# A change to a kernel

A Trainium2 kernel in raw Bass. Each change is traced through the code before it is run; then its result is given, and at the end why.

## The inputs

From the reference program:

~~~python
kernel_name = 'mk_lm_tower_d1_tok_ids512_r4_48e948'
~~~

The reference program's inputs, by name, type and shape:

~~~text
x: int32 [16, 512]
L0_tok_emb_table: float32 [16, 89]
L0_tok_proj_w: float32 [528, 39]
L0_tok_proj_b: float32 [39]
L0_attn_W_qkv: float32 [128, 384]
L0_attn_b_qkv: float32 [384]
L0_attn_W_out: float32 [128, 128]
L0_attn_b_out: float32 [128]
L0_ffn_router_w: float32 [128, 8]
L0_ffn_router_b: float32 [8]
L0_ffn_Wi: float32 [8, 128, 512]
L0_ffn_Wh: float32 [8, 128, 512]
L0_ffn_b: float32 [8, 512]
L0_ffn_Wo: float32 [8, 128, 128]
L0_ffn_bo: float32 [8, 128]
~~~

## The kernel

This version passes the check below. Parts that the changes do not touch are left out, as marked.

~~~python
import concourse.bass as bass
from collections import namedtuple
from concourse import mybir
from contextlib import ExitStack
def lm_tower_kernel(nc, x_ids, frame_ids, emb_table, proj_w, proj_b, w_qkv, b_qkv, w_out, b_out,
                    router_w, router_b, wi, wh, b_lstm, wo, bo,
                    dft, vocab_col, vocab_rows, frame_rows, ident_dram, head_ones, band, parity, expert_m8, out):
    f32, f16, bf16, i32 = mybir.dt.float32, mybir.dt.float16, mybir.dt.bfloat16, mybir.dt.int32
    u16 = mybir.dt.uint16
    ALU = mybir.AluOpType
    ACT = mybir.ActivationFunctionType
    X = mybir.AxisListType.X
    P = 128
    STEPS, SEQ = x_ids.shape
    VOCAB, D_EMB = 16, 89
    D = w_out.shape[0]
    D_ENC = D - D_EMB
    NFFT, NFREQ = dft.shape[0], dft.shape[2]
    NFR = SEQ // NFFT + 1
    HEADS, DH = 8, 16
    NW = 64
    TF = SEQ - NW
    CH = TF // NW
    PAD = 8
    QB = 16
    KB = QB + 2 * PAD
    NBLK = TF // QB
    HB = NBLK // 2
    E = wi.shape[0]
    K = 2
    TILES = SEQ // P
    EPS = 1e-5
    W_SCALE, V_SCALE = 2.0 ** 6, 2.0 ** 8
    UNSCALE = 1.0 / (W_SCALE * V_SCALE)
    I, F, G, O = 0, 1, 2, 3
    ORDER = (I, G, F, O)
    HI, LO = 0, 1
    NG = 4
    Q_SCALE = 2.0 ** 4
    SP_AT = dict(ids=-16, qbd=-3, vz=1, rows=25, wrow=28)
    PE_AT = dict(emb=-10, xT=-6, qkv=-5, summary=-2, window=0, feature=6, values=12, proj=15, projT=16, x2T=19,
                 logits=21, maskT=25)
    ACT_AT = dict(h=-10, xT=-6, qkv=-5, split=-4, summary=0, window=3, pr_hi=7, feature=8, proj=15, x2T=19,
                  choice=21, maskT=25)
    DVE_AT = dict(onehot=-14, moments=-9, xn=-8, pw=-4, q_lo=-4, kv_lo=-3, v_win=-2, w_max=-1, s_max=1, s_sub=2, w_sum=3,
                  w_out=4, s_sum=5, s_norm=6, f_max=7, p_lo=8, p_T=9, f_sum=10, f_part=10, attn=13,
                  moments2=16, xn2=17, x_lo=20, choice1=21, choice2=21, weights=22)
    EARLY = 16
    LAG = 16
    MASKS_AT = 26
    YT_AT, YBACK_AT, YADD_AT = 5, 6, 7
    WT0 = 64
    XM_AT = 30
    ENC0 = 32
    ctx = ExitStack()
    with ctx:
        def sb(name, shape, dt=f32):
            return ctx.enter_context(nc.sbuf_tensor(name, shape, dt))
        def pb(name, shape, dt=f32):
            return ctx.enter_context(nc.psum_tensor(name, shape, dt))
        def sem(name):
            return ctx.enter_context(nc.semaphore(name))
        wi_sb = sb("wi_sb", [P, E, 2, 4 * P], f16)
        wh_sb = sb("wh_sb", [P, E, 4 * P])
        wo_sb = sb("wo_sb", [P, E, P])
        bias_sb = sb("bias_sb", [P, E, 4])
        C = sb("C", [P, E, K * SEQ])
        H = sb("H", [P, E, K * SEQ])
        Cx = sb("Cx", [P, K * SEQ])
        Hx = sb("Hx", [P, K * SEQ])
        tmp = sb("tmp", [P, 6, K * SEQ])
# ... lines 72 to 74 left out
        h2 = sb("h2", [P, 2, TILES, D])
        roww = sb("roww", [P, 2, SEQ])
        z32 = sb("z32", [P, SEQ])
# ... lines 78 to 107 left out
        yT_sb = attn[:, :]
# ... lines 109 to 115 left out
        ident = sb("ident", [P, P])
        identb = sb("identb", [P, P], bf16)
# ... lines 118 to 126 left out
        yp = pb("yp", [P, SEQ])
        FB = pb("FB", [P, SEQ])
        FA = pb("FA", [P, 2, SEQ])
        Place = namedtuple("Place", "rows table h_sb stats mv veps rstd xn xnT qT kw kf vw vf prod ids ew red red2 red3 oW diag diag16 vwin pr prT vwj vp vp16 khl wred attn x32 lg m4 mkw mk_sel mk_swap mw mrow wT qz pr16 prT16 FA FB")
        def place(FA, FB, rows, table, h_sb, stats, mv, veps, rstd, xn, xnT, qT, kw, kf, vw, vf, prod, ew, red, red2, red3, oW,
                  diag, vwin, pr, wred, attn, m4):
            pair16 = lambda ap, n: ap.bitcast(f16).rearrange("p (n v) -> p n v", n=n, v=2)
# ... lines 134 to 169 left out
        wi_st = stage[:, 0:4, :]
        def gate_at(gate, e):
            return {I: e % 2, G: 2 + e % 2, F: 4, O: 5}[gate]
        TANH_C = gate_at(F, 0)
        NBJ = STEPS * NFR
# ... lines 175 to 177 left out
        VH, GP = VOCAB // 2, 64
# ... lines 179 to 189 left out
        SC = 384
        NSC = VH * NBJ // SC
        sq = [tmp[0:NP2, 0:2, b * SEQ:b * SEQ + SC] for b in range(2)]
        enc_dram = nc.dram_tensor("enc_scratch", (NBJ, D_ENC), f32, kind="Internal").ap()
        mask_dram = nc.dram_tensor("mask_scratch", (STEPS, K * E, SEQ), f16, kind="Internal").ap()
        mw_dram = nc.dram_tensor("mw_scratch", (STEPS, E, SEQ), f32, kind="Internal").ap()
# ... lines 196 to 231 left out
        s_tanh = sem("s_tanh")
# ... lines 233 to 235 left out
        s_tc = sem("s_tc")
        s_h = sem("s_h")
        s_row_in = [sem("s_row_in0"), sem("s_row_in1")]
        s_z = sem("s_z")
        s_wohalf = sem("s_wohalf")
        s_y = sem("s_y")
        s_yT = sem("s_yT")
        s_yback = sem("s_yback")
        s_yadd = sem("s_yadd")
        s_out = sem("s_out")
# ... lines 246 to 249 left out
        S = {n: sem("f_" + n) for n in names.split()}
        def is_zero(b):
            return isinstance(b, int) and b == 0
        def is_one(b):
            return isinstance(b, int) and b == 1
        def run_front(front, t, s):
            if s == -1:
                front(t, 0)
                if t - LAG >= -EARLY:
                    front(t - LAG, 1)
                return
            if s == 0 and t < LAG:
                front(t + NG * E - LAG, 1)
            if 0 < s < STEPS - 1:
                front(t, s + 1)
            if s + 2 < STEPS and t >= NG * E - EARLY:
                front(t - NG * E, s + 2)
        def run_steps(step):
            for s in range(STEPS):
                step(s, s % 2, s == 0, s == STEPS - 1)
        def gates_to(s, e, g):
            if s == 0:
                return e * (NG - 1) + (g + 1 if g < 2 else NG - 1)
            return E * (NG - 1) + ((s - 1) * E + e) * NG + g + 1
        def width(s):
            return SEQ if s in (0, STEPS - 1) else K * SEQ
        def copies_to(s, e):
            n, full = (s - 1) * E + e + 1, (STEPS - 2) * E
            return 16 * (K * min(n, full) + max(0, n - full))
        def row(ap):
            return ap.rearrange("(a n) -> a n", a=1)
        def col(ap):
            return ap.rearrange("(n a) -> n a", a=1)
# ... lines 283 to 292 left out
        def _(sp):
            def load(dst, src, s):
                sp.dma_start(dst, src).then_inc(s, 16)
# ... lines 296 to 314 left out
            def front(t, b):
                B = places[min(b, 1)]
# ... lines 317 to 347 left out
            def sp_ids(b):
                B = places[min(b, 1)]
# ... lines 350 to 361 left out
            def mask_in(s, e):
                if e == 0:
                    sp.wait_ge(S["mout"], (s + 1) * 16)
                if e >= 2 or not is_zero(s):
                    sp.wait_ge(s_xm, s * E + e - 1)
                swapped = (s - 1) * E + e - 1
                if swapped > 0:
                    sp.wait_ge(s_h_swap, swapped)
                    sp.wait_ge(s_c_swap, swapped)
                sp.wait_ge(s_enc_out, 32)
                src = mask_dram[bass.ds(s, 1), :, :].rearrange("a (k e) t -> (a k) e t", k=K)[:, e, :]
                sp.dma_start(masks[:, e % 2, :, :], src.rearrange("(a k) t -> a k t", a=1)
                             .to_broadcast([P, K, SEQ])).then_inc(s_mask_in[e % 2], 16)
            def rows_in(s, e):
                if e == 0:
                    sp.wait_ge(S["wout"], (s + 1) * 16)
                n = s * E + e
                if n >= 2:
                    sp.wait_ge(s_z, n - 1)
                sp.dma_start(roww[:, e % 2, :], mw_dram[s, e:e + 1, :].to_broadcast([P, SEQ])) \
                    .then_inc(s_row_in[e % 2], 16)
            def copy_c(s, e):
                n = (s - 1) * E + e
                sp.wait_ge(s_c, n + 1)
                if n:
                    sp.wait_ge(s_c_swap, n)
                if s == 1:
                    sp.wait_ge(s_fill, 2 * E)
                    sp.wait_ge(S["ybo"], 1)
                    sp.wait_ge(S["wout"], 16)
                for k in range(width(s) // SEQ):
                    sp.dma_start(Cx[:, k * SEQ:(k + 1) * SEQ], C[:, e, (1 - k) * SEQ:(2 - k) * SEQ]).then_inc(s_c_copy, 16)
            def copy_h(s, e):
                n = (s - 1) * E + e
                sp.wait_ge(s_h, n + 1)
                if n:
                    sp.wait_ge(s_h_swap, n)
                if s == 1:
                    sp.wait_ge(s_fill, 2 * E)
                for k in range(width(s) // SEQ):
                    sp.dma_start(Hx[:, k * SEQ:(k + 1) * SEQ], H[:, e, (1 - k) * SEQ:(2 - k) * SEQ]).then_inc(s_h_copy, 16)
            def store(s, par):
                sp.wait_ge(s_yadd, s + 1)
                sp.wait_ge(s_enc_out, 32)
                sp.dma_start(out[bass.ds(s, 1), :, :].rearrange("a (t p) d -> p (a t) d", p=P),
                             h2[:, par, :, :]).then_inc(s_out, 16)
            def step(s, par, first, last):
                for t in range(NG * E):
                    e, g = t // NG, t % NG
                    if t == 9 and not first:
                        store(s - 1, 1 - par)
                    run_front(front, t, s)
                    if g == 0 and e < E - 1 and not first:
                        copy_c(s, e + 1)
                    elif g == 0 and e == E - 1 and not last:
                        copy_c(s + 1, 0)
                    if g == 1 and e < E - 2:
                        mask_in(s, e + 2)
                    if g == 2 and e < E - 2 and not first:
                        copy_h(s, e + 2)
                    elif g == 2 and e >= E - 2 and not last:
                        copy_h(s + 1, e + 2 - E)
                    if t in (MASKS_AT, MASKS_AT + 1) and not last:
                        mask_in(s + 1, t - MASKS_AT)
                    if g == 3 and e < E - 1:
                        rows_in(s, e + 1)
                    elif g == 3 and not last:
                        rows_in(s + 1, 0)
            for t in range(-EARLY, NG * E):
                run_front(front, t, -1)
                if t == PE_AT["values"] + 1:
                    sp.wait_ge(S["O"], 1)
                    load(wh_sb[:, :, :], wh.rearrange("e i n -> i e n"), s_wh_load)
                if t in (MASKS_AT, MASKS_AT + 1):
                    mask_in(0, t - MASKS_AT)
            rows_in(0, 0)
            run_steps(step)
            store(STEPS - 1, (STEPS - 1) % 2)
            sp.wait_ge(s_out, 16 * STEPS)
        @block.tensor
        def _(pe):
            mm = nc.tensor.matmul
            def keep_busy(n):
                for _ in range(n):
                    mm(yp[:, :], zeros[:, 0:P], zeros[:, 0:SEQ], start=True, stop=True)
            zeros = xnT[:, :].bitcast(f16)
            pe.wait_ge(s_warm, 1)
            keep_busy(9)
            pe.wait_ge(s_dft_lo, 1)
            for c in range(NSC):
                if c >= 2:
                    pe.wait_ge(s_sq, 2 * (c - 1))
                pe.wait_ge(s_oh64, 2 * (c + 1))
                for r in range(2):
                    for g in range(2):
                        at = GP if g == 0 else 0
                        for v in (HI, LO):
                            last = mm(gates[0:NP2, c % 2, r * SEQ:r * SEQ + SC], dftz[:, v, r, at:at + NP2],
                                      onehot64[:, g * VH * NBJ + c * SC:g * VH * NBJ + (c + 1) * SC],
                                      start=(g == 0 and v == HI), stop=(g == 1 and v == LO))
# ... lines 462 to 465 left out
            for v in range(VH):
                last = mm(FA[0:D_ENC, 0, 0:NBJ], pw_sb[:, v * D_ENC:(v + 1) * D_ENC], mag[:, v * NBJ:(v + 1) * NBJ],
                          start=(v == 0), stop=(v == VH - 1))
            last.then_inc(s_encT, 1)
            pe.wait_ge(s_const, 16 * len(consts))
            pe.wait_ge(s_encT_sb, 1)
            for (c0, n, at) in ((0, P, 0), (P, NBJ - P, 64)):
                last = nc.tensor.transpose(FA[0:n, 1, at:at + D_ENC], encT[:, c0:c0 + n], ident[0:D_ENC, 0:D_ENC])
            last.then_inc(s_enc, 1)
            def front(t, b):
                B = places[min(b, 1)]
# ... lines 477 to 494 left out
                if t == PE_AT["qkv"]:
# ... lines 496 to 499 left out
                    for j, dst, s in ((0, B.FA[:, 0, :], "qp"), (1, B.FA[:, 1, :], "kp"), (2, B.FB[:, :], "vp")):
                        mm(dst, wqkv_sb[:, j * D:(j + 1) * D], B.xnT[:, :], start=True, stop=True).then_inc(S[s], 1)
                if t == PE_AT["summary"]:
                    pe.wait_ge(S["pw"], b1)
                    pe.wait_ge(S["v"], b1)
                    mm(B.FB[:, :], hones[:, :], B.prod[:, :], start=True, stop=True).then_inc(S["sw"], 1)
                if t == PE_AT["window"]:
                    pe.wait_ge(S["qbd"], 64 * b1)
# ... lines 508 to 519 left out
                if t == PE_AT["feature"]:
                    pe.wait_ge(S["pf"], b1)
                    mm(B.FB[:, 0:TF], hones[:, :], B.prod[:, 0:TF], start=True, stop=True).then_inc(S["sf"], 1)
                if t == PE_AT["values"]:
                    pe.wait_ge(S["prT"], b1)
# ... lines 525 to 530 left out
                if t == PE_AT["proj"]:
                    pe.wait_ge(S["attn"], b1)
                    mm(B.FA[:, 1, :], wout_sb[:, :], B.attn[:, :], start=True, stop=True).then_inc(S["projT"], 1)
                if t == PE_AT["projT"]:
                    pe.wait_ge(S["projS"], b1)
                    for i in range(TILES):
                        last = nc.tensor.transpose(B.FB[:, i * D:(i + 1) * D], B.xnT[:, i * P:(i + 1) * P], ident[:, :])
                    last.then_inc(S["proj"], 1)
                if t == PE_AT["x2T"]:
                    pe.wait_ge(S["xn2"], b1)
                    for i in range(TILES):
                        last = nc.tensor.transpose(B.FB[:, i * P:(i + 1) * P], B.xn[:, i, :], ident[:, :])
                    last.then_inc(S["x2p"], 1)
                if t == PE_AT["logits"]:
                    pe.wait_ge(S["x32"], b1)
                    pe.wait_ge(S["attn"], b1)
                    for i in range(TILES):
                        last = mm(B.FA[:, 1, i * E:(i + 1) * E], B.x32[:, i * P:(i + 1) * P], rw_sb[:, :], start=True, stop=True)
                    last.then_inc(S["lgp"], 1)
                if t == PE_AT["maskT"]:
                    pe.wait_ge(S["mwc"], b1)
                    pe.wait_ge(S["xlo"], b1)
                    for i in range(TILES):
                        last = nc.tensor.transpose(B.FB[0:WT0 + E, i * P:(i + 1) * P], B.mkw[:, i, :], ident[:, :])
                    last.then_inc(S["mwp"], 1)
            def unit_gate(s, e, g, first):
                gate = ORDER[g]
                n = gates_to(s, e, g)
                slot = (n - 1) % 2
                if n > 2:
                    pe.wait_ge(s_tanh, n - 2)
                if g == 0:
                    pe.wait_ge(s_xm, s * E + e + 1)
                    if not first:
                        pe.wait_ge(s_h_swap, s * E + e - E + 1)
                rows_of = slice(gate * P, (gate + 1) * P)
                fed, other = gates[:, slot, 0:SEQ], gates[:, slot, SEQ:2 * SEQ]
                for wpart, vpart in ((HI, HI), (HI, LO), (LO, HI)):
                    last = mm(fed, wi_sb[:, e, wpart, rows_of], xm[:, e % 2, vpart, :],
                              start=(wpart == HI and vpart == HI), stop=(first and wpart == LO))
                if not first:
                    last = mm(fed, wh_sb[:, e, rows_of], H[:, e, 0:SEQ], start=False, stop=True)
                if width(s) > SEQ:
                    last = mm(other, wh_sb[:, e, rows_of], H[:, e, SEQ:2 * SEQ], start=True, stop=True)
                last.then_inc(s_gate, 1)
            def unit_y(s, e):
                pe.wait_ge(s_z, s * E + e + 1)
                mm(yp[:, :], wo_sb[:, e, :], z32[:, :], start=False, stop=(e == E - 1)).then_inc(s_y, 1)
            def y_bias(s):
                pe.wait_ge(S["wT"], s + 1)
                if s:
                    pe.wait_ge(s_yadd, s)
                mm(yp[:, :], bo_sb[WT0:WT0 + E, :], places[min(s, 1)].wT, start=True, stop=False).then_inc(S["ybo"], 1)
            def y_back(s):
                pe.wait_ge(s_yT, s + 1)
                for i in range(TILES):
                    last = nc.tensor.transpose(yp[:, i * P:(i + 1) * P], yT_sb[:, i * P:(i + 1) * P], ident[:, :])
                last.then_inc(s_yback, 1)
            def step(s, par, first, last):
                if s == 1:
                    pe.wait_ge(s_wh, 3)
                for t in range(NG * E):
                    e, g = t // NG, t % NG
                    if not first or ORDER[g] != F:
                        unit_gate(s, e, g, first)
                    if g == 1 and e == 2:
                        y_bias(s)
                        unit_y(s, 0)
                    if g == 0 and e > 2:
                        unit_y(s, e - 2)
                    elif g == 0 and e < 2 and not first:
                        unit_y(s - 1, e - 2 + E)
                    if t == YBACK_AT and not first:
                        y_back(s - 1)
                    run_front(front, t, s)
            pe.wait_ge(s_const, 16 * len(consts))
            pe.wait_ge(s_pad, 1)
            pe.wait_ge(s_prep, 3)
            def busy_ones(n):
                for _ in range(n):
                    mm(yp[:, :], identb[:, :], identb[:, :].rearrange("p (a k) -> p a k", a=1)
                       .to_broadcast([P, TILES, P]), start=True, stop=True)
            BUSY = {PE_AT["emb"]: 14, PE_AT["qkv"]: 3, PE_AT["summary"]: 18, PE_AT["window"]: 19,
                    PE_AT["feature"]: 12, PE_AT["values"]: 3, PE_AT["projT"]: 15, PE_AT["logits"]: 11,
                    PE_AT["maskT"]: 11, PE_AT["emb"] + NG * E: 13}
            busy_ones(5)
            for t in range(-EARLY, NG * E):
                run_front(front, t, -1)
                busy_ones(BUSY.get(t, 0))
            pe.wait_ge(s_wlo, 3)
            pe.wait_ge(s_wohalf, 1)
            run_steps(step)
            unit_y(STEPS - 1, E - 2)
            unit_y(STEPS - 1, E - 1)
            y_back(STEPS - 1)
        @block.scalar
        def _(act):
            A = nc.scalar.activation
            act.dma_start(dft_sb, dft.rearrange("n c f -> n (c f)")).then_inc(s_dft_in, 16)
            act.wait_ge(s_pad, 1)
            A(red[:, 0:1], kf[:, 0:1], ACT.Sqrt)
            act.wait_ge(s_dft_in, 16)
            act.wait_ge(s_dz, 1)
            A(dftz[:, HI, :, GP:NP2], dft_sb.rearrange("n (r f) -> n r f", r=2), ACT.Copy, scale=V_SCALE).then_inc(s_dft_hi, 1)
            for c in range(NSC):
                act.wait_ge(s_dft, 2 * c + 2)
                if c >= 2:
                    act.wait_ge(s_msq, c - 1)
                for r in range(2):
                    A(sq[c % 2][:, r, :], gates[0:NP2, c % 2, r * SEQ:r * SEQ + SC], ACT.Square,
                      scale=1.0 / V_SCALE).then_inc(s_sq, 1)
            act.wait_ge(s_msq, NSC)
            A(mag, mag, ACT.Sqrt).then_inc(s_mag, 1)
            def front(t, b):
                B = places[min(b, 1)]
                b1 = b + 1
                if t == ACT_AT["h"]:
                    act.wait_ge(S["emb"], b1)
                    if b >= 2:
                        act.wait_ge(S["h2"], b)
                    A(B.h_sb[:, :, :].rearrange("p t d -> p (t d)"), B.FA[:, 0, :], ACT.Copy).then_inc(S["hsb"], 1)
                if t == ACT_AT["xT"]:
                    act.wait_ge(S["xnTp"], b1)
                    A(B.xnT[:, :], B.FA[:, 0, :], ACT.Copy).then_inc(S["xnT"], 1)
                if t == ACT_AT["qkv"]:
                    act.wait_ge(s_prep, 3)
                    act.wait_ge(S["qp"], b1)
                    if b >= 2:
                        act.wait_ge(S["S"], b)
                    A(B.qT[:, :], B.FA[:, 0, :], ACT.Identity, bias=bqkv_sb[:, 0:1], scale=DH ** -0.5).then_inc(S["q"], 1)
                    act.wait_ge(S["q"], b1)
                    if b >= 2:
# ... lines 663 to 668 left out
                    A(B.kw[:, :], B.FA[:, 1, 0:NW], ACT.Identity, bias=bqkv_sb[:, 1:2])
                    A(B.kf[:, PAD:PAD + TF], B.FA[:, 1, NW:SEQ], ACT.Identity, bias=bqkv_sb[:, 1:2]).then_inc(S["k"], 1)
                    act.wait_ge(S["vp"], b1)
                    A(B.vw[:, :], B.FB[:, 0:NW], ACT.Identity, bias=bqkv_sb[:, 2:3])
# ... lines 673 to 692 left out
                if t == ACT_AT["proj"]:
                    act.wait_ge(S["projT"], b1)
                    A(B.xnT[:, :], B.FA[:, 1, :], ACT.Identity, bias=bout_sb[:, 0:1]).then_inc(S["projS"], 1)
                if t == ACT_AT["x2T"]:
                    act.wait_ge(S["x2p"], b1)
# ... lines 698 to 711 left out
            def gate_tanh(s, e, g, first):
                gate = ORDER[g]
                n = gates_to(s, e, g)
                act.wait_ge(s_gate, n)
                m = s * E + e
                if gate == F and m >= 1:
                    act.wait_ge(s_h, m)
                elif gate == O and m >= 1:
                    act.wait_ge(s_h, m)
                elif m >= 2:
                    act.wait_ge(s_c, m - 1)
                A(tmp[:, gate_at(gate, e), 0:width(s)], gates[:, (n - 1) % 2, 0:width(s)], ACT.Tanh, bias=bias_sb[:, e, gate:gate + 1],
                  scale=UNSCALE).then_inc(s_tanh, 1)
            def cell_tanh(s, e):
                act.wait_ge(s_c, s * E + e + 1)
                if s == 0 and e:
                    act.wait_ge(s_h, e)
                A(tmp[:, TANH_C, 0:width(s)], C[:, e, 0:width(s)], ACT.Tanh, scale=0.5).then_inc(s_tc, 1)
            def y_out(s):
                act.wait_ge(s_y, (s + 1) * E)
                A(yT_sb, yp[:, :], ACT.Copy).then_inc(s_yT, 1)
            def step(s, par, first, last):
                for t in range(NG * E):
                    e, g = t // NG, t % NG
                    if not first or ORDER[g] != F:
                        gate_tanh(s, e, g, first)
                    if t == YT_AT and not first:
                        y_out(s - 1)
                    if g == 3:
                        cell_tanh(s, e)
                    run_front(front, t, s)
            def split_wi_hi():
                act.wait_ge(s_wi_load, 16)
                v = wi_st.rearrange("p a (b n) -> p (a b) n", b=2)
                for c0, c1, half in ((0, 2, 0.5), (2, 3, 1.0), (3, 4, 0.5)):
                    A(wi_sb[:, :, HI, c0 * P:c1 * P], v[:, :, c0 * P:c1 * P], ACT.Copy,
                      scale=W_SCALE * half).then_inc(s_whi, 1)
            def fill_other(dst, i):
                for e in range(E):
                    A(dst[:, e, SEQ:2 * SEQ], state0[:, i, e:e + 1].to_broadcast([P, SEQ]), ACT.Copy).then_inc(s_fill, 1)
            def scale_wh():
                act.wait_ge(s_wh_load, 16)
                for c0, c1, half in ((0, 2, 0.5), (2, 3, 1.0), (3, 4, 0.5)):
                    A(wh_sb[:, :, c0 * P:c1 * P], wh_sb[:, :, c0 * P:c1 * P], ACT.Copy,
                      scale=W_SCALE * V_SCALE * 0.5 * half).then_inc(s_wh, 1)
            act.wait_ge(s_pw_in, 48)
            act.wait_ge(s_encT, 1)
            A(encT, FA[0:D_ENC, 0, 0:NBJ], ACT.Identity, bias=pbias).then_inc(s_encT_sb, 1)
            act.wait_ge(s_enc, 1)
            A(encA, FA[:, 1, 0:D_ENC], ACT.Copy).then_inc(s_enc_sb, 1)
            A(encB, FA[0:NBJ - P, 1, 64:64 + D_ENC], ACT.Copy).then_inc(s_enc_sb, 1)
            act.wait_ge(s_const, 16 * len(consts))
            for t in range(-EARLY, NG * E):
                run_front(front, t, -1)
                if t == ACT_AT["h"]:
                    split_wi_hi()
                    A(bias_t[:, :, :], bias_sb[:, :, :], ACT.Tanh).then_inc(s_state0, 1)
                if t == ACT_AT["summary"]:
                    act.wait_ge(s_state0, 2)
                    A(state0[:, 1, :], state0[:, 0, :], ACT.Tanh, scale=0.5).then_inc(s_state0, 1)
                if t == ACT_AT["maskT"]:
                    scale_wh()
                if t == ACT_AT["window"]:
                    act.wait_ge(s_wlo, 3)
                    fill_other(C, 0)
                if t == ACT_AT["feature"]:
                    act.wait_ge(s_state0, 4)
                    fill_other(H, 2)
            run_steps(step)
            y_out(STEPS - 1)
        @block.vector
        def _(dve):
            V = nc.vector
            TT, TS, STT = V.tensor_tensor, V.tensor_scalar, V.scalar_tensor_tensor
            V.memset(dftz_flat, 0.0).then_inc(s_dz, 1)
            V.memset(xnT[:, :], 0.0).then_inc(s_warm, 1)
            V.memset(pw_sb[32:GP, :], 0.0).then_inc(s_dz, 1)
            dve.wait_ge(s_stft_in, 32)
            for v0, v1 in ((0, 3), (3, 6), (6, 8)):
                for g in range(2):
                    a, n = g * VH + v0, v1 - v0
                    TT(onehot64[:, a * NBJ:(a + n) * NBJ].rearrange("p (v n) -> p v n", n=NBJ),
                       fid.rearrange("p (a n) -> p a n", a=1).to_broadcast([NFFT, n, NBJ]),
                       vrow[:, a:a + n].rearrange("p (v a) -> p v a", a=1).to_broadcast([NFFT, n, NBJ]),
                       ALU.is_equal).then_inc(s_oh64, 1)
                if v0 == 0:
                    dve.wait_ge(s_dft_hi, 1)
                    STT(out=dftz[:, LO, :, GP:NP2], in0=dft_sb.rearrange("n (r f) -> n r f", r=2), scalar=V_SCALE,
                        in1=dftz[:, HI, :, GP:NP2], op0=ALU.mult, op1=ALU.subtract).then_inc(s_dft_lo, 1)
            for c in range(NSC):
                dve.wait_ge(s_sq, 2 * c + 2)
                TT(mag[:, c * SC:(c + 1) * SC], sq[c % 2][:, 0, :], sq[c % 2][:, 1, :], ALU.add).then_inc(s_msq, 1)
            dve.wait_ge(s_const, 16 * len(consts))
            V.tensor_copy(identb[:, :], ident[:, :]).then_inc(s_prep, 1)
            V.tensor_copy(bandb[:, :], band_sb[:, :]).then_inc(s_prep, 1)
            TS(bqkv_sb[:, 0:1], bqkv_sb[:, 0:1], DH ** -0.5, None, ALU.mult)
# ... lines 808 to 810 left out
            def split_wi_lo():
                v = wi_st.rearrange("p a (b n) -> p (a b) n", b=2)
                for n, (c0, c1, half) in enumerate(((0, 2, 0.5), (2, 3, 1.0), (3, 4, 0.5))):
                    dve.wait_ge(s_whi, n + 1)
                    STT(out=wi_sb[:, :, LO, c0 * P:c1 * P], in0=v[:, :, c0 * P:c1 * P], scalar=W_SCALE * half,
                        in1=wi_sb[:, :, HI, c0 * P:c1 * P], op0=ALU.mult, op1=ALU.subtract).then_inc(s_wlo, 1)
            def wait(name, n):
                dve.wait_ge(S[name], n)
            def norm_stats(stats, src, names):
                for i in range(TILES):
                    last = V.bn_stats(stats[:, i, :], src(i))
                last.then_inc(S[names[0]], 1)
                return last
            def c3(ap, n):
                return ap.rearrange("p (n c) -> p n c", n=n)
            def bc(ap, n, c):
                return ap.rearrange("p (n a) -> p n a", a=1).to_broadcast([P, n, c])
            def front(t, b, q):
                B = places[min(b, 1)]
# ... lines 830 to 835 left out
                if t == DVE_AT["moments"]:
# ... lines 837 to 843 left out
                    wait("bnag", b1)
                    TS(B.veps[:, :], B.mv[:, :, 1], EPS, None, ALU.add).then_inc(S["veps"], 1)
                for at, ready, src, dst in (("xn", "rstd", lambda i: B.h_sb[:, i, :], "xn"),
                                            ("xn2", "rstd2", lambda i: h2[:, q, i, :], "xn2")):
# ... lines 848 to 883 left out
                if t == DVE_AT["w_sum"]:
                    wait("ew", b1)
                    e3 = c3(B.ew[:, :], NW)
                    V.tensor_reduce(B.red[:, :], e3, axis=X, op=ALU.add).then_inc(S["rw"], 1)
                    wait("rw", b1)
                    V.reciprocal(B.red2[:, :], B.red[:, :]).then_inc(S["iw"], 1)
# ... lines 890 to 892 left out
                if t == DVE_AT["w_out"]:
                    wait("ow", b1)
                    p3 = c3(B.prod[:, :], NW)
                    V.tensor_reduce(B.red3[:, :], p3, axis=X, op=ALU.add).then_inc(S["owr"], 1)
                    wait("owr", b1)
                    wait("iw", b1)
# ... lines 899 to 917 left out
                if t == DVE_AT["s_sum"]:
                    wait("eS", b1)
                    V.tensor_reduce(B.wred[:, 1, :], c3(B.pr[:, :], NBLK), axis=X, op=ALU.add).then_inc(S["rS"], 1)
                    wait("rS", b1)
                    V.reciprocal(B.wred[:, 2, :], B.wred[:, 1, :]).then_inc(S["iS"], 1)
# ... lines 923 to 933 left out
                if t == DVE_AT["f_sum"]:
                    wait("ef", b1)
                    e3 = c3(B.ew[:, 0:TF], NW)
                    V.tensor_reduce(B.red[:, :], e3, axis=X, op=ALU.add).then_inc(S["rf"], 1)
                    wait("rf", b1)
                    V.reciprocal(B.red2[:, :], B.red[:, :]).then_inc(S["if_"], 1)
# ... lines 940 to 958 left out
                if t == DVE_AT["moments2"]:
                    wait("proj", b1)
                    if b >= 2:
                        dve.wait_ge(s_out, 16 * (b - 1))
                    TT(h2[:, q, :, :].rearrange("p t d -> p (t d)"), B.FB[:, :],
                       B.h_sb[:, :, :].rearrange("p t d -> p (t d)"), ALU.add).then_inc(S["h2"], 1)
                    wait("h2", b1)
                    norm_stats(B.stats, lambda i: h2[:, q, i, :], ("bnst2",))
                    wait("bnst2", b1)
# ... lines 968 to 971 left out
                    wait("bnag2", b1)
                    TS(B.veps[:, :], B.mv[:, :, 1], EPS, None, ALU.add).then_inc(S["veps2"], 1)
                if t == DVE_AT["x_lo"]:
                    wait("xhi", b1)
# ... lines 976 to 978 left out
                M = lambda i: B.m4[:, i, :]
                Mb = lambda i: B.m4[:, i, :].rearrange("p (t a) -> p t a", a=1).to_broadcast([P, TILES, E])
                e8 = m8_sb[:, :].rearrange("p (a e) -> p a e", a=1).to_broadcast([P, TILES, E])
                if t == DVE_AT["choice1"]:
                    wait("lgp", b1)
                    TT(L, B.FA[:, 1, 0:TILES * E].rearrange("p (t e) -> p t e", e=E),
                       rb_sb[:, :].rearrange("p (a e) -> p a e", a=1).to_broadcast([P, TILES, E]), ALU.add).then_inc(S["lg"], 1)
                    wait("lg", b1)
                    V.tensor_reduce(M(0), L, axis=X, op=ALU.max).then_inc(S["m1"], 1)
# ... lines 988 to 993 left out
                if t == DVE_AT["choice2"]:
                    wait("im1", b1)
                    TT(K1, e8, Mb(1), ALU.is_equal).then_inc(S["k1"], 1)
                    wait("k1", b1)
                    STT(out=L2, in0=K1, scalar=-3.0e38, in1=L, op0=ALU.mult, op1=ALU.add).then_inc(S["l2"], 1)
                    wait("l2", b1)
                    V.tensor_reduce(M(2), L2, axis=X, op=ALU.max).then_inc(S["m2"], 1)
# ... lines 1001 to 1009 left out
                if t == DVE_AT["weights"]:
                    wait("ed", b1)
                    TS(M(7), M(6), 1.0, None, ALU.add).then_inc(S["sd"], 1)
                    wait("sd", b1)
                    V.reciprocal(M(8), M(7)).then_inc(S["w0"], 1)
# ... lines 1015 to 1019 left out
                    TT(IX2, K2, Mb(9), ALU.mult).then_inc(S["wb"], 1)
                    TT(B.mk_sel, K1, K2, ALU.add).then_inc(S["sel"], 1)
                    if b:
                        wait("sw_", b)
# ... lines 1024 to 1031 left out
            def masked_input(s, e, par, xfirst):
                dve.wait_ge(s_mask_in[e % 2], s * (16 * E // 2) + 16 * (e // 2 + 1))
                if e == 0:
                    dve.wait_ge(S["xlo"], s + 1)
                if not xfirst:
                    n = s * E + e - 2
                    dve.wait_ge(s_gate, gates_to(n // E, n % E, NG - 1))
                mv_ = masks[:, e % 2, 0:1, :].to_broadcast([P, 2, SEQ])
                TT(xm[:, e % 2, :, :], xs[:, par, :, :], mv_, ALU.mult).then_inc(s_xm, 1)
            halves = lambda ap: ap.rearrange("p (k t) -> p k t", t=SEQ)
            def swap_h(s, e):
                dve.wait_ge(s_h_copy, copies_to(s, e))
                w = width(s)
                V.copy_predicated(halves(H[:, e, 0:w]), masks[:, e % 2, 1:2, :].to_broadcast([P, w // SEQ, SEQ]).bitcast(u16),
                                  halves(Hx[:, 0:w])).then_inc(s_h_swap, 1)
            def swap_c(s, e):
                dve.wait_ge(s_c_copy, copies_to(s, e))
                w = width(s)
                V.copy_predicated(halves(C[:, e, 0:w]), masks[:, e % 2, 1:2, :].to_broadcast([P, w // SEQ, SEQ]).bitcast(u16),
                                  halves(Cx[:, 0:w])).then_inc(s_c_swap, 1)
            def hidden(s, e):
                dve.wait_ge(s_tc, s * E + e + 1)
                dve.wait_ge(s_tanh, gates_to(s, e, 3))
                w = width(s)
                STT(out=H[:, e, 0:w], in0=tmp[:, gate_at(O, e), 0:w], scalar=1.0, in1=tmp[:, TANH_C, 0:w],
                    op0=ALU.add, op1=ALU.mult).then_inc(s_h, 1)
            def input_part(s, e, first):
                dve.wait_ge(s_tanh, gates_to(s, e, 1))
                at_i, at_g = tmp[:, gate_at(I, e), 0:width(s)], tmp[:, gate_at(G, e), 0:width(s)]
                if first:
                    STT(out=C[:, e, 0:SEQ], in0=at_i, scalar=1.0, in1=at_g,
                        op0=ALU.add, op1=ALU.mult).then_inc(s_c, 1)
                    return
                STT(out=at_i, in0=at_i, scalar=1.0, in1=at_g,
                    op0=ALU.add, op1=ALU.mult).then_inc(s_u, 1)
            def cell(s, e):
                dve.wait_ge(s_tanh, gates_to(s, e, 2))
                dve.wait_ge(s_c_swap, s * E + e - E + 1)
                w = width(s)
                at_f = tmp[:, gate_at(F, e), 0:w]
                STT(out=at_f, in0=at_f, scalar=1.0, in1=C[:, e, 0:w],
                    op0=ALU.add, op1=ALU.mult).then_inc(s_v, 1)
                dve.wait_ge(s_v, s * E + e - E + 1)
                dve.wait_ge(s_u, s * E + e - E + 1)
                STT(out=C[:, e, 0:w], in0=at_f, scalar=0.5, in1=tmp[:, gate_at(I, e), 0:w],
                    op0=ALU.mult, op1=ALU.add).then_inc(s_c, 1)
            def chosen(s, e):
                n = s * E + e
                dve.wait_ge(s_row_in[e % 2], 16 * (s * (E // 2) + e // 2 + 1))
                dve.wait_ge(s_h, n + 1)
                if n:
                    dve.wait_ge(s_y, n)
                TT(z32[:, :], H[:, e, 0:SEQ], roww[:, e % 2, :], ALU.mult).then_inc(s_z, 1)
            def add_y(s, par):
                dve.wait_ge(s_yback, s + 1)
                dve.wait_ge(S["h2"], s + 1)
                flat = h2[:, par, :, :].rearrange("p t d -> p (t d)")
                TT(flat, flat, yp[:, :], ALU.add).then_inc(s_yadd, 1)
            def step(s, par, first, last):
                for t in range(NG * E):
                    e, g = t // NG, t % NG
                    if g == 0 and e:
                        hidden(s, e - 1)
                    elif g == 0 and not first:
                        hidden(s - 1, E - 1)
                    if g == 1 and e < E - 1:
                        masked_input(s, e + 1, par, first and e == 0)
                    if g == 1 and e < E - 1 and not first:
                        swap_h(s, e + 1)
                    if t == XM_AT and not last:
                        masked_input(s + 1, 0, 1 - par, False)
                        swap_h(s + 1, 0)
                    if t == YADD_AT and not first:
                        add_y(s - 1, 1 - par)
                    if g == 3 and e < E - 1 and not first:
                        swap_c(s, e + 1)
                    elif g == 3 and e == E - 1 and not last:
                        swap_c(s + 1, 0)
                    if g == 2 and e:
                        chosen(s, e - 1)
                    elif g == 2 and not first:
                        chosen(s - 1, E - 1)
                    run_front(lambda u, b: front(u, b, b % 2), t, s)
                    if g == 1:
                        input_part(s, e, first)
                    if g == 2 and not first:
                        cell(s, e)
            dve.wait_ge(s_pad, 1)
            V.memset(lab[:, :, :], 0.0)
            for t in range(-EARLY, NG * E):
                run_front(lambda u, b: front(u, b, b % 2), t, -1)
                if t == DVE_AT["xn"]:
                    split_wi_lo()
                    dve.wait_ge(s_state0, 1)
                    STT(out=state0[:, 0, :], in0=bias_t[:, :, I], scalar=1.0, in1=bias_t[:, :, G],
                        op0=ALU.add, op1=ALU.mult).then_inc(s_state0, 1)
                if t == DVE_AT["w_out"]:
                    dve.wait_ge(s_state0, 3)
                    STT(out=state0[:, 2, :], in0=bias_t[:, :, O], scalar=1.0, in1=state0[:, 1, :],
                        op0=ALU.add, op1=ALU.mult).then_inc(s_state0, 1)
                if t == DVE_AT["moments2"]:
                    dve.wait_ge(s_wo_load, 48)
                    TS(wo_sb[:, :, :], wo_sb[:, :, :], 0.5, None, ALU.mult).then_inc(s_wohalf, 1)
            masked_input(0, 0, 0, True)
            run_steps(step)
            hidden(STEPS - 1, E - 1)
            chosen(STEPS - 1, E - 1)
            add_y(STEPS - 1, (STEPS - 1) % 2)
        @block.gpsimd
        def _(pool):
            G_ = nc.gpsimd
            for side in (kf0, vf0):
                G_.memset(side[:, 0:PAD], 0.0)
                G_.memset(side[:, PAD + TF:], 0.0)
            G_.memset(kf[:, 0:PAD], 0.0)
            G_.memset(kf[:, PAD + TF:], 0.0)
            G_.memset(vf[:, 0:PAD], 0.0)
            G_.memset(vf[:, PAD + TF:], 0.0)
            G_.memset(mhalf[:, :], -0.5).then_inc(s_pad, 1)
            pool.wait_ge(s_msq, NSC)
            G_.memset(diag0_flat, 0.0).then_inc(s_zero, 1)
            pool.wait_ge(s_dft, 2 * NSC)
            pool.wait_ge(s_enc, 1)
            pool.wait_ge(S["onehot"], 1)
            G_.memset(diag_flat, 0.0).then_inc(s_zero, 1)
            def front(t, b):
                B = places[min(b, 1)]
                b1 = b + 1
                for at, ve, rs in (("moments", "veps", "rstd"), ("moments2", "veps2", "rstd2")):
                    if t == DVE_AT[at]:
                        pool.wait_ge(S[ve], b1)
                        G_.tensor_tensor(B.rstd[:, :], B.veps[:, :], mhalf[:, :], ALU.pow).then_inc(S[rs], 1)
            def step(s, par, first, last):
                for t in range(NG * E):
                    run_front(front, t, s)
            pool.wait_ge(s_zero, 2)
            for t in range(-EARLY, NG * E):
                run_front(front, t, -1)
            run_steps(step)
def kernel(**inputs):
# ... lines 1172 to 1176 left out
    STEPS, SEQ = ids.shape
    NFFT, VOCAB, ENC0, D_EMB, D = 64, 16, 32, 89, 128
    NFR, NFREQ, P, DH, PAD, QB, E = SEQ // NFFT + 1, NFFT // 2 + 1, 128, 16, 8, 16, 8
# ... lines 1180 to 1194 left out
    data = {
# ... lines 1196 to 1204 left out
        "vocab_rows": np.tile(np.arange(VOCAB, dtype=np.float32), (NFFT, 1)),
# ... lines 1206 to 1210 left out
        "expert_m8": np.tile(np.arange(E, dtype=np.float32) - E, (P, 1)),
# ... lines 1212 to 1214 left out
    for name, a in data.items():
        a = np.ascontiguousarray(a)
        arrays["in_" + name] = a
        args.append(nc.dram_tensor("in_" + name, a.shape, mb.dt.from_np(a.dtype), kind="ExternalInput").ap())
    args.append(nc.dram_tensor("out_dram", (STEPS, SEQ, D), mb.dt.float32, kind="ExternalOutput").ap())
# ... lines 1220 to 1223 left out
~~~

## The check

Each version is built for the chip and then run in the instruction-level simulator with its race detector on. The run must end, and the outputs must be finite and agree with the reference within bounds. A version can fail by a data race, a semaphore race, a deadlock, NaN or inf, wrong values, a read of memory that it has not written, or a refusal by the build. The simulator fills memory that was never written with NaN and refuses most reads of bytes that still belong to an earlier tile.

## Change 1, to the kernel above

~~~diff
--- before.py
+++ after.py
@@ -405,6 +405,12 @@
                 sp.wait_ge(s_enc_out, 32)
                 sp.dma_start(out[bass.ds(s, 1), :, :].rearrange("a (t p) d -> p (a t) d", p=P),
                              h2[:, par, :, :]).then_inc(s_out, 16)
+            def store_halves():
+                s, n = STEPS - 1, TILES // 2
+                for r in range(2):
+                    sp.wait_ge(s_yadd, s + 1 + r)
+                    sp.dma_start(out[s, r * n * P:(r + 1) * n * P, :].rearrange("(t p) d -> p t d", p=P),
+                                 h2[:, s % 2, r * n:(r + 1) * n, :]).then_inc(s_out, 16)
             def step(s, par, first, last):
                 for t in range(NG * E):
                     e, g = t // NG, t % NG
@@ -436,8 +442,8 @@
                     mask_in(0, t - MASKS_AT)
             rows_in(0, 0)
             run_steps(step)
-            store(STEPS - 1, (STEPS - 1) % 2)
-            sp.wait_ge(s_out, 16 * STEPS)
+            store_halves()
+            sp.wait_ge(s_out, 16 * (STEPS + 1))
         @block.tensor
         def _(pe):
             mm = nc.tensor.matmul
@@ -575,12 +581,25 @@
                 last.then_inc(s_gate, 1)
             def unit_y(s, e):
                 pe.wait_ge(s_z, s * E + e + 1)
-                mm(yp[:, :], wo_sb[:, e, :], z32[:, :], start=False, stop=(e == E - 1)).then_inc(s_y, 1)
+                mm(yp[:, :], wo_sb[:, e, :], z32[:, :], start=False, stop=(e == (E - 3 if s == STEPS - 1 else E - 1))).then_inc(s_y, 1)
             def y_bias(s):
                 pe.wait_ge(S["wT"], s + 1)
                 if s:
                     pe.wait_ge(s_yadd, s)
                 mm(yp[:, :], bo_sb[WT0:WT0 + E, :], places[min(s, 1)].wT, start=True, stop=False).then_inc(S["ybo"], 1)
+            Y = FA[:, 0, :]
+            def y_rows_zero():
+                nil = identb[0:1, P // 2:P].rearrange("p (a k) -> p a k", a=1).to_broadcast([1, 2 * TILES, P // 2])
+                mm(Y, identb[0:1, :], nil, start=True, stop=False, skip_group_check=True)
+            def y_rows(e, i, w, stop):
+                return mm(Y[:, i * P:(i + 1) * P], w[:, i * P:(i + 1) * P], wo_sb[:, e, :],
+                          start=False, stop=stop, skip_group_check=True)
+            def y_rows_last():
+                for r in range(2):
+                    pe.wait_ge(s_z, STEPS * E + r)
+                    for i in range(r * TILES // 2, (r + 1) * TILES // 2):
+                        last = y_rows(E - 1, i, H[:, E - 1, 0:SEQ], i == TILES - 1)
+                    last.then_inc(s_yback, 1)
             def y_back(s):
                 pe.wait_ge(s_yT, s + 1)
                 for i in range(TILES):
@@ -620,9 +639,15 @@
             pe.wait_ge(s_wlo, 3)
             pe.wait_ge(s_wohalf, 1)
             run_steps(step)
-            unit_y(STEPS - 1, E - 2)
-            unit_y(STEPS - 1, E - 1)
-            y_back(STEPS - 1)
+            y_rows_zero()
+            pe.wait_ge(s_z, STEPS * E - 1)
+            for i in range(TILES):
+                y_rows(E - 2, i, z32, False)
+            pe.wait_ge(s_yT, STEPS)
+            for i in range(TILES):
+                mm(Y[:, i * P:(i + 1) * P], yT_sb[:, i * P:(i + 1) * P], ident[:, :],
+                   start=False, stop=False, skip_group_check=True)
+            y_rows_last()
         @block.scalar
         def _(act):
             A = nc.scalar.activation
@@ -728,7 +753,7 @@
                     act.wait_ge(s_h, e)
                 A(tmp[:, TANH_C, 0:width(s)], C[:, e, 0:width(s)], ACT.Tanh, scale=0.5).then_inc(s_tc, 1)
             def y_out(s):
-                act.wait_ge(s_y, (s + 1) * E)
+                act.wait_ge(s_y, (s + 1) * E if s < STEPS - 1 else (s + 1) * E - 2)
                 A(yT_sb, yp[:, :], ACT.Copy).then_inc(s_yT, 1)
             def step(s, par, first, last):
                 for t in range(NG * E):
@@ -737,6 +762,8 @@
                         gate_tanh(s, e, g, first)
                     if t == YT_AT and not first:
                         y_out(s - 1)
+                    if last and e == E - 1 and g == 0:
+                        y_out(s)
                     if g == 3:
                         cell_tanh(s, e)
                     run_front(front, t, s)
@@ -778,7 +805,6 @@
                     act.wait_ge(s_state0, 4)
                     fill_other(H, 2)
             run_steps(step)
-            y_out(STEPS - 1)
         @block.vector
         def _(dve):
             V = nc.vector
@@ -1082,6 +1108,24 @@
                 if n:
                     dve.wait_ge(s_y, n)
                 TT(z32[:, :], H[:, e, 0:SEQ], roww[:, e % 2, :], ALU.mult).then_inc(s_z, 1)
+            def chosen_last():
+                s, e = STEPS - 1, E - 1
+                half = [slice(r * SEQ // 2, (r + 1) * SEQ // 2) for r in range(2)]
+                dve.wait_ge(s_row_in[e % 2], 16 * (s * (E // 2) + e // 2 + 1))
+                dve.wait_ge(s_tanh, gates_to(s, e, 3))
+                for r in range(2):
+                    STT(out=H[:, e, half[r]], in0=tmp[:, gate_at(O, e), half[r]], scalar=1.0, in1=roww[:, e % 2, half[r]],
+                        op0=ALU.add, op1=ALU.mult).then_inc(s_h, 1)
+                    if r == 0:
+                        dve.wait_ge(s_tc, STEPS * E)
+                    dve.wait_ge(s_h, STEPS * E + r)
+                    TT(H[:, e, half[r]], H[:, e, half[r]], tmp[:, TANH_C, half[r]], ALU.mult).then_inc(s_z, 1)
+            def add_rows():
+                s, n = STEPS - 1, TILES // 2
+                for r in range(2):
+                    dve.wait_ge(s_yback, s + 1 + r)
+                    flat = h2[:, s % 2, r * n:(r + 1) * n, :].rearrange("p t d -> p (t d)")
+                    TT(flat, flat, FA[:, 0, r * n * P:(r + 1) * n * P], ALU.add).then_inc(s_yadd, 1)
             def add_y(s, par):
                 dve.wait_ge(s_yback, s + 1)
                 dve.wait_ge(S["h2"], s + 1)
@@ -1134,9 +1178,8 @@
                     TS(wo_sb[:, :, :], wo_sb[:, :, :], 0.5, None, ALU.mult).then_inc(s_wohalf, 1)
             masked_input(0, 0, 0, True)
             run_steps(step)
-            hidden(STEPS - 1, E - 1)
-            chosen(STEPS - 1, E - 1)
-            add_y(STEPS - 1, (STEPS - 1) % 2)
+            chosen_last()
+            add_rows()
         @block.gpsimd
         def _(pool):
             G_ = nc.gpsimd
~~~

### Trace

1. Hunks, in order.
 - SP: adds `store_halves`, two DMAs of `h2[:, s % 2, ...]`, each waiting on `s_yadd`. The final `s_out` wait rises to 16 * (STEPS + 1).
 - PE: `unit_y` moves its stop flag in the last step. New `y_rows_zero`, `y_rows` and `y_rows_last` work on `Y = FA[:, 0, :]`.
 - PE tail: two `unit_y` calls and `y_back` give way to zeroing Y, unit E-2 from `z32`, an identity matmul of `yT_sb`, and unit E-1 from H in two halves, each incrementing `s_yback`.
 - ACT: the last `y_out` moves to e = E-1, g = 0, with `s_y` lowered by 2.
 - DVE: `chosen_last` (H, tmp, roww; `s_h`, `s_z`) and `add_rows` (h2, FA; `s_yback`, `s_yadd`) replace the tail.

2. Sizes. NSC = VH * NBJ // 384 with VH = 8 and NFR = 9 fits STEPS = 16: NBJ = 144, NSC = 3, and NBJ - P = 16. With SEQ = 512, TILES = 4 and E = 8. A [P, SEQ] fp32 PSUM row is 2 KiB. So `yp` and `FB` are one bank each, `FA` is two, and `FA[:, 0, :]` is exactly one bank on all four quadrants.

3. Is `yp` complete when the moved `y_out` copies it? In step 15, unit 0 runs at e = 2, g = 1, and units 1 to 5 run at e = 3 to 7, g = 0. The stop flag falls on unit E - 3 = 5. `s_y` is then 120 + 6 = 126, and the ACT wait is 16 * 8 - 2 = 126. The copy holds the bias and units 0 to 5. Closed by the matching count.

4. Can that ACT wait lock up? `unit_y(15, 5)` waits for `s_z` 126, given by `chosen(15, 5)` at DVE t = 26. That needs `s_h` 126 from `hidden(15, 5)` at t = 24 and `s_y` 125 from unit 4 at PE t = 24. `hidden(15, 5)` needs `s_tc` 126, which ACT issues at t = 23. ACT blocks only at t = 28, after all these. No cycle.

5. `yT_sb` is `attn`. The earlier `y_back(14)` reads it on PE at t = 6, and PE matmuls complete in order, so the unit 5 increment that ACT awaits follows that read. `run_front` calls nothing at s = 15, because `0 < s < STEPS - 1` and `s + 2 < STEPS` both fail. `s_yT` reaches 15 from `y_out(14)` and 16 from the moved call, matching PE's `pe.wait_ge(s_yT, STEPS)`.

6. Is `FA[:, 0, :]` free at the tail? The last front, b = 15, ends in step 14. Its printed later stages form a chain through `S["attn"]`, `S["projS"]`, `S["xn2"]`, `S["x32"]` and `S["mwc"]`, all awaited by PE. Some middle readers are left out, but the results PE awaits descend from the scores there. No printed line leaves a reader pending.

7. `y_rows_zero`: `identb[0:1, 64:128]` is row 0 of the identity off the diagonal, so zeros. The broadcast is [1, 8, 64] = 512 columns with K = 1, both sides bf16. `start=True` clears the bank's bits and writes zeros to all 128 partitions and 512 columns. The Trainium skill's PSUM page says that later matmuls without `first_mm` add where the bit is set, so all following matmuls accumulate. Legal and right.

8. Algebra. `w[:, tile].T @ wo_sb[:, e, :]` gives [token, out], the transpose of the old product. `yT_sb.T @ ident` puts the first six units and the bias in the same layout. Unit 6 uses `z32` at `s_z` 127, which `chosen(15, 6)` raises after waiting for `s_y` 126. Nothing rewrites `z32` afterwards. Correct.

9. `chosen_last`. Before it, `s_h` is 127. At r = 0 the STT raises it to 128, and the waits are `s_tc` 128 and `s_h` 128; the TT raises `s_z` to 128. At r = 1 the figures are `s_h` 129 and `s_z` 129. PE waits for 128 and then 129. Each dependent DVE read has its semaphore wait. H is written only after `s_tanh` for the last O gate, so PE's gate reads of H have finished. The `roww` slot 1 wait is 16 * (60 + 4) = 1024, matching 64 loads. The product (o+1) * row * tanh is the old value regrouped. Closed.

10. Output counts. `s_yback` is 15 after `y_back(14)`, and the two halves make 16 and 17; `add_rows` waits for 16 and 17. `s_yadd` goes 15, 16, 17, and SP waits for 16 and 17. `s_out` ends at 15 + 2 = 17 increments of 16. Slices `r * n * P` with n = 2 cover rows 0:256 and 256:512. Closed.

11. Do PE and DVE meet in Y's bank?
 - PE, r = 0: waits for `s_z` 128, writes columns 0:256, increments `s_yback` to 16.
 - PE, r = 1: waits only for `pe.wait_ge(s_z, STEPS * E + r)` = 129, then writes columns 256:512.
 - DVE: after the TT that gives `s_z` 129, `add_rows` at r = 0 waits for `s_yback` 16 and reads `FA[:, 0, 0:256]`.

 The bytes are disjoint, but both are in one 2 KiB bank and on all four quadrants. PE's second half does not await `s_yadd`, and DVE's first read awaits 16, not 17. Both are released by about the same event, the end of DVE's second TT, provided PE's first half is finished, and it has had the second STT and TT to finish. So PE's four-quadrant writes for tiles 2 and 3 start as DVE begins reading tiles 0 and 1.

12. Is there an indirect order? DVE's r = 0 add comes after its `s_z` 129 increment in DVE order, which allows PE to start but does not make DVE await PE. No other semaphore joins them. The Trainium skill's PSUM page states that a TensorE write and a VectorE read of one bank and quadrant at once raise `PSUM_COLLISION`, even at disjoint columns, with wrong data for the reader. `skip_group_check` relaxes the accumulation group check; it adds no wait. Followed to a failure.

13. Remaining. The r = 1 add waits for 17, after PE is done. `add_rows` omits the `S["h2"]` wait, but the front's own `wait("h2", b1)` ran on DVE in step 14. `store_halves` omits `s_enc_out`, already awaited by the earlier `store` calls on SP.

14. Weighing. Counts, algebra, accumulation bits and deadlock all close. The one fault is the halved tail: DVE reads the first half of Y's bank while PE may write its second half, unordered, with overlap on the likely schedule. If only byte overlap were examined the version would come through. The forecast is a data race in the form of a PSUM bank conflict.

Verdict before the run: it fails with a data race (chance of passing: 30 in 100).

### Result

The version failed with a data race.

~~~text
PsumBankConflict: PSUM bank conflict (core 0): PE WRITE(FA) and the earlier DVE READ(FA) both use PSUM bank 6, partitions 0-31, and nothing orders them: the earlier instruction is DVE instruction #2444 and engine PE is only synchronized with DVE instructions through #2443.
Prior Instruction I-17672 : DVE TensorTensor wait:S[s_yback]>=16 out=[dt.float32@h2_set+512:[[1024, 128], [1, 256]]] in=[dt.float32@h2_set+512:[[1024, 128], [1, 256]], dt.float32@FA_set:[[1024, 128], [1, 256]]] op=AluOpType.add  update:S[s_yadd]++1
Current Instruction I-9795 :  PE Matmult wait:S[s_z]>=129 out=[dt.float32@FA_set+256:[[1024, 128], [1, 128]]] in=[dt.float32@wo_sb_set+896:[[1024, 128], [1, 128]], dt.float32@H_set+7424:[[8192, 128], [1, 128]]] start_tensor_calc=False stop_tensor_calc=False tile_size=(128, 128) tile_position=(0, 0) 
~~~

## Trying a fix

Steps 11 and 12 found it: DVE #2444 reads `FA` after `s_yback` 16; PE's +256 write awaits only `s_z` 129, so PE knows DVE through #2443. Separate banks for the halves preserve their overlap; awaiting `s_yadd` or 17 would serialize it.

~~~diff
--- before.py
+++ after.py
@@ -588,10 +588,13 @@
                     pe.wait_ge(s_yadd, s)
                 mm(yp[:, :], bo_sb[WT0:WT0 + E, :], places[min(s, 1)].wT, start=True, stop=False).then_inc(S["ybo"], 1)
-            Y = FA[:, 0, :]
+            def Y(i):
+                n = TILES // 2
+                return FA[:, i // n, (i % n) * P:(i % n + 1) * P]
             def y_rows_zero():
                 nil = identb[0:1, P // 2:P].rearrange("p (a k) -> p a k", a=1).to_broadcast([1, 2 * TILES, P // 2])
-                mm(Y, identb[0:1, :], nil, start=True, stop=False, skip_group_check=True)
+                for r in range(2):
+                    mm(FA[:, r, :], identb[0:1, :], nil, start=True, stop=False, skip_group_check=True)
             def y_rows(e, i, w, stop):
-                return mm(Y[:, i * P:(i + 1) * P], w[:, i * P:(i + 1) * P], wo_sb[:, e, :],
+                return mm(Y(i), w[:, i * P:(i + 1) * P], wo_sb[:, e, :],
                           start=False, stop=stop, skip_group_check=True)
             def y_rows_last():
@@ -599,5 +602,5 @@
                     pe.wait_ge(s_z, STEPS * E + r)
                     for i in range(r * TILES // 2, (r + 1) * TILES // 2):
-                        last = y_rows(E - 1, i, H[:, E - 1, 0:SEQ], i == TILES - 1)
+                        last = y_rows(E - 1, i, H[:, E - 1, 0:SEQ], i == (r + 1) * TILES // 2 - 1)
                     last.then_inc(s_yback, 1)
             def y_back(s):
@@ -646,5 +649,5 @@
             pe.wait_ge(s_yT, STEPS)
             for i in range(TILES):
-                mm(Y[:, i * P:(i + 1) * P], yT_sb[:, i * P:(i + 1) * P], ident[:, :],
+                mm(Y(i), yT_sb[:, i * P:(i + 1) * P], ident[:, :],
                    start=False, stop=False, skip_group_check=True)
             y_rows_last()
@@ -1126,5 +1129,5 @@
                     dve.wait_ge(s_yback, s + 1 + r)
                     flat = h2[:, s % 2, r * n:(r + 1) * n, :].rearrange("p t d -> p (t d)")
-                    TT(flat, flat, FA[:, 0, r * n * P:(r + 1) * n * P], ALU.add).then_inc(s_yadd, 1)
+                    TT(flat, flat, FA[:, r, 0:n * P], ALU.add).then_inc(s_yadd, 1)
             def add_y(s, par):
                 dve.wait_ge(s_yback, s + 1)
~~~

Tiles 0 and 1 now use `FA[:, 0, 0:256]`, tiles 2 and 3 `FA[:, 1, 0:256]`, so DVE's first read and PE's second half share no bank. Each bank is zeroed with its own `start=True`; no count changes. The new risk is an earlier reader of `FA[:, 1, :]`: the logits read waits at `lg`, and the later `mwc` that PE awaits likely descends from it. A hidden later fault is possible, but a pass is likely. Chance of passing: 88 in 100.

The patched version passed the check.

The run confirms that the patched version builds and passes, with values and race detector clean in the simulator; it was not run on a chip. Separate banks cure the fault and keep the two-half overlap, for a second PSUM bank and one more zeroing matmul. "the logits read waits at `lg`" is wrong: that read waits for `lgp` and raises `lg`. The step from `lg` to `mwc` rested on left-out lines; no conflict was reported there.

## Why change 1 failed

The deciding rule is in the Trainium skill's PSUM page: two engines may not use one bank and quadrant at once. That page measures an error and wrong data even at disjoint columns, so on a chip an overlap would raise that error and could return wrong data to the read; that was not run. Before the change, `y_back` incremented `s_yback` once, after all its transposes, so `add_y` read only after PE had finished.

The trace in hindsight. The forecast was right. Step 11 decided it and step 12 closed off any other order. Step 2 took 16 steps and SEQ 512 because they fit; the message bears both out, since the DVE wait for 16 is STEPS and an H row of 8192 is 8 * 2 * 512. Step 6 rested partly on left-out front lines. The patched version keeps the semaphore counts, the moved `y_out` and the regrouped product of steps 3 to 5 and 8 to 10, so those doubts close as far as the simulator goes.

To carry over. When a PSUM result is split so that one half is read while TensorE still writes the other, check that the halves lie in different banks or quadrants, or that a semaphore orders them; disjoint columns of one bank are not enough.
